# Redistribution of the first three chunks' convolution taps among PE, ACT/Pool and DVE, with the start-up schedules that follow from it

A Trainium2 kernel in raw Bass, reviewed for correctness before it was run.

## The reference

~~~python
import numpy as np
import jax
import jax.numpy as jnp
def _softmax(x, axis=-1):
    return jax.nn.softmax(x, axis=axis)
def _gelu(x):
    return jax.nn.gelu(x, approximate=True)
def _silu(x):
    return jax.nn.silu(x)
def _sigmoid(x):
    return jax.nn.sigmoid(x)
def _layernorm(x, axis=-1, eps=1e-05):
    m = jnp.mean(x, axis=axis, keepdims=True)
    v = jnp.var(x, axis=axis, keepdims=True)
    return (x - m) / jnp.sqrt(v + eps)
def _scatter_add(tgt, idx, src, axis=0):
    return tgt.at[idx].add(src)
def _segment_sum(src, seg, n):
    return jax.ops.segment_sum(src, seg, n)
kernel_name = 'mk_cond_resid_d2_seqx_r4_eb8187'
def setup_inputs(seed: int=0):
    np.random.seed(seed)
    _w = jnp.asarray
    def _rec_inputs():
        import jax
        import jax.numpy as jnp
        _rk = jax.random.key(seed)
        x = -0.0003929 + 0.9999 * jax.random.normal(jax.random.fold_in(_rk, 1), (16, 256, 256), jnp.float32)
        _lenS = 256 - jax.random.randint(jax.random.fold_in(_rk, 7), (16,), 0, max(1, 256 // 4) + 1, jnp.int32)
        _lenS2 = 256 - jax.random.randint(jax.random.fold_in(_rk, 8), (16,), 0, max(1, 256 // 4) + 1, jnp.int32)
        cond_1024 = 0.00061147 + 0.102565 * jax.random.normal(jax.random.fold_in(_rk, 11), (16, 256), jnp.float32)
        return (x, cond_1024)
    x, cond_1024 = _rec_inputs()
    def _L0_cond_setup():
        import jax, jax.numpy as jnp
        import numpy as np
        key = jax.random.key(seed)
        ks = jax.random.split(key, 8)
        B, L, D, N, K = (4, 1024, 256, 64, 4)
        return {'x': jax.random.normal(ks[0], (B, L, D), dtype=jnp.float32), 'conv_w': jax.random.normal(ks[1], (K, 1, D), dtype=jnp.float32) * 0.1, 'conv_b': jnp.zeros((D,), dtype=jnp.float32), 'Wp': jax.random.normal(ks[2], (D, 2 * N), dtype=jnp.float32) * (1.0 / np.sqrt(D)), 'bp': jnp.zeros((2 * N,), dtype=jnp.float32), 'Ws': jax.random.normal(ks[3], (D, N), dtype=jnp.float32) * (1.0 / np.sqrt(D)), 'bs': jnp.zeros((N,), dtype=jnp.float32), 'A_log': jax.random.normal(ks[4], (N,), dtype=jnp.float32) * 0.02, 'dt_log': jax.random.normal(ks[5], (N,), dtype=jnp.float32) * 0.02, 'Wo': jax.random.normal(ks[6], (N, D), dtype=jnp.float32) * (1.0 / np.sqrt(N)), 'bo': jnp.zeros((D,), dtype=jnp.float32)}
    _L0_cond_all = _L0_cond_setup()
    _L0_cond_in = {k: v for k, v in _L0_cond_all.items() if k in ('conv_b', 'Wp', 'bp', 'Ws', 'bs', 'A_log', 'dt_log', 'Wo', 'bo')}
    del _L0_cond_all
    def _L1_cond_setup():
        import jax, jax.numpy as jnp
        import numpy as np
        import math
        N, T, D, H = (128, 128, 256, 256)
        key = jax.random.key(seed)
        k1, k2, k3, k4 = jax.random.split(key, 4)
        x = jax.random.normal(k1, (N, T, D), dtype=jnp.float32)
        h0 = jax.random.normal(k2, (N, H), dtype=jnp.float32)
        Wx = jax.random.normal(k3, (D, H), dtype=jnp.float32) / math.sqrt(D)
        Wh = jax.random.normal(k4, (H, H), dtype=jnp.float32) / math.sqrt(H)
        b = jnp.zeros((H,), dtype=jnp.float32)
        return {'x': x, 'h0': h0, 'Wx': Wx, 'Wh': Wh, 'b': b}
    _L1_cond_all = _L1_cond_setup()
    _L1_cond_in = {k: v for k, v in _L1_cond_all.items() if k in ('Wx', 'Wh', 'b')}
    del _L1_cond_all
    return {'x': x, 'cond_1024': cond_1024, 'L0_cond_conv_b': _L0_cond_in['conv_b'], 'L0_cond_Wp': _L0_cond_in['Wp'], 'L0_cond_bp': _L0_cond_in['bp'], 'L0_cond_Ws': _L0_cond_in['Ws'], 'L0_cond_bs': _L0_cond_in['bs'], 'L0_cond_A_log': _L0_cond_in['A_log'], 'L0_cond_dt_log': _L0_cond_in['dt_log'], 'L0_cond_Wo': _L0_cond_in['Wo'], 'L0_cond_bo': _L0_cond_in['bo'], 'L1_cond_Wx': _L1_cond_in['Wx'], 'L1_cond_Wh': _L1_cond_in['Wh'], 'L1_cond_b': _L1_cond_in['b']}
def reference(x, cond_1024, L0_cond_conv_b, L0_cond_Wp, L0_cond_bp, L0_cond_Ws, L0_cond_bs, L0_cond_A_log, L0_cond_dt_log, L0_cond_Wo, L0_cond_bo, L1_cond_Wx, L1_cond_Wh, L1_cond_b):
    import jax
    import jax.numpy as jnp
    def _L0_cond_ref(x, conv_w, conv_b, Wp, bp, Ws, bs, A_log, dt_log, Wo, bo):
        import jax, jax.numpy as jnp
        import numpy as np
        B, L, D = x.shape
        K = conv_w.shape[0]
        N = Ws.shape[1]
        x_pad = jnp.pad(x, ((0, 0), (K - 1, 0), (0, 0)))
        conv = conv_b + sum((x_pad[:, k:k + L, :] * conv_w[k, 0] for k in range(K)))
        proj = conv @ Wp + bp
        B_t = jax.nn.softplus(proj[..., :N])
        C_t = jnp.tanh(proj[..., N:])
        u = x @ Ws + bs
        A = -jax.nn.softplus(A_log)
        dt = jax.nn.softplus(dt_log)
        decay = 1.0 + dt * A
        def step(state, inputs):
            u_t, b_t, c_t = inputs
            state = decay * state + dt * b_t * u_t
            return (state, c_t * state)
        init = jnp.zeros((B, N), dtype=x.dtype)
        xs = tuple((jnp.swapaxes(a, 0, 1) for a in (u, B_t, C_t)))
        _, ys = jax.lax.scan(step, init, xs, unroll=4)
        y = jnp.swapaxes(ys, 0, 1)
        return y @ Wo + bo
    def _L1_cond_ref(x, h0, Wx, Wh, b):
        import jax, jax.numpy as jnp
        import numpy as np
        import math
        N, T, D, H = (128, 128, 256, 256)
        xW = jnp.einsum('ntd,dh->nth', x, Wx) + b
        def step(h_prev, xw_t):
            h_next = jnp.tanh(h_prev @ Wh + xw_t)
            return (h_next, h_next)
        _, hs = jax.lax.scan(step, h0, jnp.swapaxes(xW, 0, 1))
        return jnp.swapaxes(hs, 0, 1)
    x = x + _L0_cond_ref(x, cond_1024[:, None, :], L0_cond_conv_b, L0_cond_Wp, L0_cond_bp, L0_cond_Ws, L0_cond_bs, L0_cond_A_log, L0_cond_dt_log, L0_cond_Wo, L0_cond_bo)
    x = x + _L1_cond_ref(x, cond_1024, L1_cond_Wx, L1_cond_Wh, L1_cond_b)
    return x
_drawn_inputs = setup_inputs
def setup_inputs(seed=0):
    import zlib
    import numpy as np
    out = dict(_drawn_inputs(seed))
    spreads = {'L0_cond_conv_b': (0.0, 0.1),
     'L0_cond_bp': (0.0, 0.1),
     'L0_cond_bs': (0.0, 0.1),
     'L0_cond_bo': (0.0, 0.1),
     'L1_cond_b': (0.0, 0.1)}
    factors = {'L0_cond_A_log': 22.436, 'L0_cond_dt_log': 8.0}
    for name, (base, spread) in spreads.items():
        noise = np.random.default_rng([zlib.crc32(name.encode()), seed]).standard_normal(out[name].shape)
        drawn = base * np.exp(spread * noise) if base else spread * noise
        out[name] = jnp.asarray(drawn.astype(out[name].dtype))
    for name, factor in factors.items():
        out[name] = (out[name] * factor).astype(out[name].dtype)
    return out
~~~

## The kernel before

This version passed the check below.

Parts that the change does not touch are left out, as marked.

~~~python
import concourse.bass as bass
from concourse import mybir
from contextlib import ExitStack
FP32 = mybir.dt.float32
BF16 = mybir.dt.bfloat16
ACT = mybir.ActivationFunctionType
ALU = mybir.AluOpType
SQUARE_SCALE = 0.5188665390014648
LOG1P = [(-0.042396362870931625, 0.8761447668075562), (-0.7386612892150879, 0.7267640233039856),
         (-1.2038626670837402, 0.11630015820264816), (0.5237411260604858, 0.29748833179473877)]
class Chunk:
    def __init__(self, lap, at):
        self.lap, self.at = lap, at
    def __add__(self, d):
        return Chunk(self.lap, self.at + d)
    def count(self, per_chunk, plus):
        v = per_chunk * self.at + plus
        return v if isinstance(self.lap, int) else self.lap * (4 * per_chunk) + v
    def laps(self, per_lap, plus=0):
        v = per_lap * (self.at // 4 + 1 + plus)
        return v if isinstance(self.lap, int) else self.lap * per_lap + v
    @property
    def slot(self):
        return self.at % 4
    @property
    def pair(self):
        return self.at % 2
def build(nc, x, cond, conv_b, Wp, bp, Ws, bs, A_log, dt_log, Wo, bo, Wx, Wh, b, out):
    B, L, D = x.shape
    N = Ws.shape[1]
    TAPS = B
    P = 128
    HALVES = D // P
    STEPS = 16
    COLS = STEPS * B
    CHUNKS = L // STEPS
    RING = 4
    HALO = (TAPS - 1) * B
    TILE_T = P // B
    TILES = COLS // P
    BH = B // 2
    POOL_TAPS = 8
    PE_TAPS = {0: (4, 6), 1: (4, 6), 2: (3, 3)}
    FIRST_POOL_TAPS = {1: (4, 4), 2: (5, 5)}
    FIRST_LOOPED, LAPS = 1, 3
    assert CHUNKS == FIRST_LOOPED + RING * LAPS + 3 and 2 * N == P and TILES == 2 and HALVES == 2
    ctx = ExitStack()
    with ctx:
        def sb(name, shape, dt=FP32):
            return ctx.enter_context(nc.sbuf_tensor(name, shape, dt))
        def sem(name):
            return ctx.enter_context(nc.semaphore(name))
        MOST = max(max(taps) for taps in PE_TAPS.values())
        Wp_sb = sb("Wp_sb", [P, HALVES, 2 * N])
        Ws_sb = sb("Ws_sb", [P, HALVES, N])
        Wx_sb = sb("Wx_sb", [P, HALVES, D])
        Wh_sb = sb("Wh_sb", [P, HALVES, D])
        Wh_rest = sb("Wh_rest", [P, HALVES, D])
        Wh_parts = sb("Wh_parts", [P, 3, HALVES, D], BF16)
        diagonals = sb("diagonals", [P, HALVES, MOST, P])
        Wo_bo = sb("Wo_bo", [N + 1, D])
        Wo_boT = sb("Wo_boT", [P, HALVES, N + 1])
        Wox = sb("Wox", [N + 1, D])
        b_row = sb("b_row", [N + 1, D])
        cond_rows = sb("cond_rows", [B + 1, D])
        bp_row = sb("bp_row", [1, 2 * N])
        n_rows = sb("n_rows", [3, N])
        columns = sb("columns", [P, HALVES * (TAPS + 1) + 4])
        taps = columns[:, 0:HALVES * (TAPS + 1)].rearrange("p (h k) -> p h k", h=HALVES)
        conv_bT = taps[:, :, TAPS]
        after = HALVES * (TAPS + 1)
        bp_col = columns[:, after:after + 1]
        bs_col = columns[:, after + 1:after + 2]
        logs = columns[:, after + 2:after + 4]
        warm = sb("warm", [P, len(LOG1P)])
        logs_abs = sb("logs_abs", [P, 2])
        logs_exp = sb("logs_exp", [P, 2])
        logs_squares = sb("logs_squares", [P, len(LOG1P), 2])
        logs_sp = sb("logs_sp", [P, 2])
        dt_A = sb("dt_A", [P, 1])
        decay = sb("decay", [P, 1])
        decays = sb("decays", [P, BH, STEPS])
        ident = sb("ident", [P, P])
        x_rows = sb("x_rows", [P, RING, TILES, D])
        x_again = sb("x_again", [P, RING, TILES, D])
        xT = sb("xT", [P, HALVES, HALO + RING * COLS])
        products = sb("products", [P, 4, COLS])
        pool_conv = sb("pool_conv", [P, 2, HALVES, COLS])
        conv = sb("conv", [P, 2, HALVES, COLS])
        z_abs = sb("z_abs", [P, BH, STEPS])
        z_exp = sb("z_exp", [P, BH, STEPS])
        z_squares = sb("z_squares", [P, len(LOG1P), BH, STEPS])
        z_relu = sb("z_relu", [P, BH, STEPS])
        shifts = sb("shifts", [P, len(LOG1P)])
        u_sb = sb("u_sb", [P, BH, STEPS])
        c_tanh = sb("c_tanh", [P, BH, STEPS])
        drive = sb("drive", [P, BH, STEPS])
        state = sb("state", [P, 2, BH, STEPS])
        yT = sb("yT", [N + 1, RING, COLS])
        hT = sb("hT", [P, RING, HALVES, COLS])
        h_rest = sb("h_rest", [P, 2, HALVES, B])
        h_last = sb("h_last", [P, 2, HALVES, B], BF16)
        out_rows = sb("out_rows", [P, RING, D])
        BANK = 512
        psum = ctx.enter_context(nc.psum_tensor("psum", [P, 8 * BANK], FP32))
        rec_ps = [psum[:, 2 * q * BANK:2 * (q + 1) * BANK].rearrange("p (m n) -> p m n", m=HALVES)
                  for q in range(2)]
        xt_ps, proj_ps, *out_ps = [psum[:, q * BANK:(q + 1) * BANK] for q in range(4, 8)]
        w_in = {n: sem("in_" + n) for n in ("Wp", "Ws", "Wx", "Wh", "Wo", "bo", "b", "cond", "conv_b", "vectors")}
        rows_in = [sem(f"rows_in{r}") for r in range(RING)]
        again_in = [sem(f"again_in{r}") for r in range(RING)]
        cleared = sem("cleared")
        ident_ready = sem("ident_ready")
        taps_ps_ready = sem("taps_ps_ready")
        vectors_ps_ready = sem("vectors_ps_ready")
        vectors_ready = sem("vectors_ready")
        shifts_ready = sem("shifts_ready")
        diagonals_ready = sem("diagonals_ready")
        diagonal_sums = sem("diagonal_sums")
        act_warm = sem("act_warm")
        taps_ready = sem("taps_ready")
        h0_ready = sem("h0_ready")
        WoT_ps_ready = sem("WoT_ps_ready")
        WoT_ready = sem("WoT_ready")
        Wox_ps_ready = sem("Wox_ps_ready")
        Wox_copied = sem("Wox_copied")
        Wox_ready = sem("Wox_ready")
        split = sem("split")
        consts = sem("consts")
        logs_act = sem("logs_act")
        xt_ps_ready = sem("xt_ps_ready")
        xt_ready = sem("xt_ready")
        halo_ready = sem("halo_ready")
        pool_step = sem("pool_step")
        product_ready = sem("product_ready")
        pool_base = [sem(f"pool_base{h}") for h in range(HALVES)]
        conv_step = [sem(f"conv_step{h}") for h in range(HALVES)]
        conv_ready = [sem(f"conv_ready{h}") for h in range(HALVES)]
        proj_ready = sem("proj_ready")
# ... lines 140 to 156 left out
        SPLITS = 4
        CLEARED = 4
        FIRST_AT = dict(project=3, transposes=0, evacuate=2, absolutes=5, exponential=6, squares={7: (0, 1), 8: (2, 3)},
                        relus=9, inputs=10, tanhs=11,
                        tail={7: (0,), 8: (1,), 9: (2,), 10: (3, 4), 11: (5, 6), 12: (7, 8), 13: (9,)})
        USUAL_AT = dict(project=0, transposes=4, evacuate=6, absolutes=2, exponential=3,
                        squares={4: (0,), 5: (1,), 6: (2,), 7: (3,)}, relus=8, inputs=9, tanhs=10,
                        tail={5: (0,), 6: (1,), 7: (2,), 8: (3,), 9: (4,), 10: (5,), 11: (6, 7), 12: (8, 9)})
        CARRIED = 7
        CHAIN = len(LOG1P) + 4
# ... lines 167 to 174 left out
        PRODUCTS = HALVES * POOL_TAPS
        SUMS = HALVES * (POOL_TAPS - 1)
        FIRST_SUMS = sum(FIRST_POOL_TAPS[1]) + sum(FIRST_POOL_TAPS[2])
        def is_early(c):
            return isinstance(c.lap, int) and c.at in FIRST_POOL_TAPS
        def sums_before(c, h, k):
            if is_early(c):
                first = sum(FIRST_POOL_TAPS[1]) * (c.at - 1) + sum(FIRST_POOL_TAPS[c.at][:h]) + k - PE_TAPS[c.at][h]
                return lambda plus: first + plus
            return lambda plus: (c + -3).count(SUMS, FIRST_SUMS + h * (POOL_TAPS - 1) + k - 1 + plus)
        def product_slot(c, h, k):
            return sums_before(Chunk(0, c.at), h, k)(0) % 4
        def dve_first(c, h):
            return PE_TAPS[c.at][h] + FIRST_POOL_TAPS[c.at][h] if is_early(c) else POOL_TAPS
        def dve_taps_before(c, h, k):
            steps = [TAPS - PE_TAPS[0][h]] + [TAPS - dve_first(Chunk(0, n), h) - 1 for n in FIRST_POOL_TAPS]
            if is_early(c):
                return sum(steps[:c.at]) + k - dve_first(c, h)
# ... lines 193 to 230 left out
        def _(pool):
# ... lines 232 to 253 left out
            for h in range(HALVES):
                n = max(PE_TAPS[c][h] for c in PE_TAPS)
                pool.tensor_tensor(diagonals[:, h, 0:n, :], ident[:, :].unsqueeze(1).broadcast_to([P, n, P]),
                                   taps[:, h, 0:n].unsqueeze(2).broadcast_to([P, n, P]),
# ... lines 258 to 262 left out
            pool.tensor_tensor(Wh_parts[:, 2, :, :], Wh_rest[:, :, :], Wh_parts[:, 1, :, :], ALU.subtract).then_inc(split, 1)
            for n in FIRST_POOL_TAPS:
                for h in range(HALVES):
                    for k in range(FIRST_POOL_TAPS[n][h]):
                        add_taps(Chunk(0, n), h, PE_TAPS[n][h] + k, PE_TAPS[n][h])
            def window(c, w):
                if exists(w, 3):
# ... lines 270 to 277 left out
        def _(act):
# ... lines 279 to 294 left out
                act.wait_ge(xt_ready, c.count(HALVES, h + 1))
                end = HALO + COLS * RING
                nc.scalar.activation(xT[:, h, 0:HALO], xT[:, h, end - HALO:end], ACT.Copy).then_inc(halo_ready, 1)
            def from_diagonals(n, h):
                act.wait_ge(diagonal_sums, n * HALVES + h + 1)
                nc.scalar.activation(pool_conv[:, n % 2, h, :], rec_ps[1][:, h, (n - 1) * COLS:n * COLS], ACT.Identity,
                                     bias=conv_bT[:, h:h + 1]).then_inc(pool_base[h], 1)
            def multiply(c, h, k):
                at = HALO + COLS * c.slot + (k - TAPS + 1) * B
                src = xT[:, h, at:at + COLS]
                weight = taps[:, h, k:k + 1]
                if k == 0:
                    act.wait_ge(xt_ready, c.count(HALVES, h + 1))
                    if c.slot == 0 and c.at >= RING:
                        act.wait_ge(halo_ready, c.laps(HALVES, -1))
                    act.wait_ge(conv_ready[h], c.count(1, -1))
                    nc.scalar.activation(pool_conv[:, c.pair, h, :], src, ACT.Identity, scale=weight,
                                         bias=conv_bT[:, h:h + 1]).then_inc(pool_base[h], 1)
                    return
                if is_early(c) and k == PE_TAPS[c.at][h]:
                    act.wait_ge(xt_ready, c.count(HALVES, h + 1))
                if not (c.at == 1 and is_early(c) and sums_before(c, h, k)(0) < 4):
                    act.wait_ge(pool_step, sums_before(c, h, k)(-3))
                nc.scalar.activation(products[:, product_slot(c, h, k), :], src, ACT.Copy,
                                     scale=weight).then_inc(product_ready, 1)
            FIRST_PRODUCTS = [(n, h, PE_TAPS[n][h] + k) for n in FIRST_POOL_TAPS for h in range(HALVES)
                              for k in range(FIRST_POOL_TAPS[n][h])]
            FIRST_PRODUCTS += [(3, i // POOL_TAPS, i % POOL_TAPS) for i in range(PRODUCTS - CARRIED)]
            def multiply_first(first, end):
                for n, h, k in FIRST_PRODUCTS[first:end]:
                    multiply(Chunk(0, n), h, k)
            def absolutes(c):
                act.wait_ge(proj_ready, c.count(1, 1))
                if c.at >= 1:
                    act.wait_ge(y_ready, c.count(2, 0))
                for half, rows in packed:
                    nc.scalar.activation(z_abs[rows, :, :], unpacked(proj_ps[0:N, 0:COLS], half), ACT.Abs,
                                         bias=bp_col[0:N, :]).then_inc(abs_ready, 1)
            def exponential(c):
                act.wait_ge(abs_ready, c.count(2, 2))
                nc.scalar.activation(z_exp[:, :, :], z_abs[:, :, :], ACT.Exp, scale=-1.0).then_inc(exp_ready, 1)
            def squares(c, factors):
                if 0 in factors:
                    act.wait_ge(exp_ready, c.count(1, 1))
                for i in factors:
                    nc.scalar.activation(z_squares[:, i, :, :], z_exp[:, :, :], ACT.Square, scale=SQUARE_SCALE,
                                         bias=shifts[:, i:i + 1]).then_inc(squares_ready, 1)
            def relus(c):
                for half, rows in packed:
                    nc.scalar.activation(z_relu[rows, :, :], unpacked(proj_ps[0:N, 0:COLS], half), ACT.Relu,
                                         bias=bp_col[0:N, :]).then_inc(relu_ready, 1)
            def inputs(c):
                for half, rows in packed:
                    nc.scalar.activation(u_sb[rows, :, :], unpacked(proj_ps[0:N, COLS:2 * COLS], half),
                                         ACT.Identity, bias=bs_col[0:N, :]).then_inc(u_ready, 1)
            def tanhs(c):
                for half, rows in packed:
                    last = nc.scalar.activation(c_tanh[rows, :, :], unpacked(proj_ps[N:P, 0:COLS], half),
                                                ACT.Tanh, bias=bp_col[N:P, :])
                    last.then_inc(tanh_ready, 1)
            evacuate(Chunk(0, 0), 0)
            evacuate(Chunk(0, 0), 1)
            act.wait_ge(taps_ready, 1)
            nc.scalar.activation(hT[:, RING - 1, :, COLS - B:COLS], taps[:, :, 0:TAPS], ACT.Copy).then_inc(h_ready, 1)
            evacuate(Chunk(0, 1), 0)
            evacuate(Chunk(0, 1), 1)
            act.wait_ge(vectors_ps_ready, 1)
            nc.scalar.activation(columns[:, after:], out_ps[1][:, 0:4], ACT.Copy).then_inc(vectors_ready, 1)
            act.wait_ge(vectors_ready, 1)
            nc.scalar.activation(logs_abs[:, :], logs, ACT.Abs).then_inc(logs_act, 1)
            act.wait_ge(logs_act, 1)
            nc.scalar.activation(logs_exp[:, :], logs_abs[:, :], ACT.Exp, scale=-1.0).then_inc(logs_act, 1)
            act.wait_ge(logs_act, 2)
            for i in range(len(LOG1P)):
                nc.scalar.activation(logs_squares[:, i, :], logs_exp[:, :], ACT.Square, scale=SQUARE_SCALE,
                                     bias=shifts[:, i:i + 1]).then_inc(logs_act, 1)
            act.wait_ge(WoT_ps_ready, 1)
            nc.scalar.activation(Wo_boT[:, :, :], out_ps[1][:, 4:4 + HALVES * (N + 1)].rearrange("p (k n) -> p k n", k=HALVES),
                                 ACT.Copy).then_inc(WoT_ready, 1)
            inputs(Chunk(0, 0))
            act.wait_ge(w_in["Wh"], 16)
            nc.scalar.activation(Wh_parts[:, 0, :, :], Wh_sb[:, :, :], ACT.Copy).then_inc(split, 1)
            multiply_first(0, 4)
            act.wait_ge(split, 2)
            nc.scalar.activation(Wh_parts[:, 1, :, :], Wh_rest[:, :, :], ACT.Copy).then_inc(split, 1)
            from_diagonals(1, 0)
            absolutes(Chunk(0, 0))
            exponential(Chunk(0, 0))
            squares(Chunk(0, 0), (0, 1, 2, 3))
            relus(Chunk(0, 0))
            multiply_first(4, 5)
            from_diagonals(1, 1)
            evacuate(Chunk(0, 2), 0)
            evacuate(Chunk(0, 2), 1)
            tanhs(Chunk(0, 0))
            multiply_first(5, 8)
            act.wait_ge(Wox_ps_ready, 1)
            nc.scalar.activation(Wox[:, :], out_ps[0][0:N + 1, 0:D], ACT.Copy).then_inc(Wox_copied, 1)
            multiply_first(8, 10)
            from_diagonals(2, 0)
            multiply_first(10, 11)
            from_diagonals(2, 1)
            multiply_first(11, 12)
            FIRST_PRODUCTS_AT = [2, 2, 1, 1, 1, 1, 1, 1, 1, 1, 1, 1, 1, 0, 0, 0]
            BEFORE = 12
            assert BEFORE + sum(FIRST_PRODUCTS_AT) == len(FIRST_PRODUCTS)
            def window(c, w):
                for s in range(STEPS):
                    act.wait_ge(mm_ready, c.count(STEPS, s + 1))
                    cols = slice(s * B, (s + 1) * B)
                    nc.scalar.activation(hT[:, c.slot, :, cols], rec_ps[c.pair][:, :, cols], ACT.Tanh).then_inc(h_ready, 1)
                    at = FIRST_AT if w == 0 else USUAL_AT
                    if exists(w, 1):
                        n = c + 1
                        if s == at["absolutes"]:
                            absolutes(n)
                        if s == at["exponential"]:
                            exponential(n)
                        squares(n, at["squares"].get(s, ()))
                        if s == at["relus"]:
                            relus(n)
                        if s == at["inputs"]:
                            inputs(n)
                        if s == at["tanhs"]:
                            tanhs(n)
                    if w == 0:
                        multiply_first(BEFORE + sum(FIRST_PRODUCTS_AT[:s]), BEFORE + sum(FIRST_PRODUCTS_AT[:s + 1]))
                    elif exists(w, 2) and s < CARRIED - 1:
                        for i in range(PRODUCTS - CARRIED + (s + 1 if s else 0), PRODUCTS - CARRIED + s + 2):
                            multiply(c + 2, i // POOL_TAPS, i % POOL_TAPS)
                    if exists(w, 3):
                        if s - at["evacuate"] in (0, 1):
                            evacuate(c + 3, s - at["evacuate"])
                        if w != 0 and s >= CARRIED:
                            multiply(c + 3, (s - CARRIED) // POOL_TAPS, (s - CARRIED) % POOL_TAPS)
                        if (c + 3).slot == RING - 1 and s in (14, 15):
                            history(c + 3, s - 14)
                    if exists(w, -1) and s == 11:
                        store(c + -1, 1)
                    if exists(w, -1) and s == 1:
                        store(c + -1, 0)
            windows(act, window)
            store(Chunk(0, CHUNKS - 1), 0)
            store(Chunk(0, CHUNKS - 1), 1)
        @block.tensor
        def _(pe):
            def transposes(c, j):
                if j == 0:
                    pe.wait_ge(rows_in[c.slot], c.laps(16 * TILES))
                    if c.at >= 1:
                        pe.wait_ge(xt_ready, c.count(HALVES, 0))
                for h in range(HALVES):
                    last = nc.tensor.transpose(xt_ps[:, h * COLS + j * P:h * COLS + (j + 1) * P],
                                               x_rows[:, c.slot, j, h * P:(h + 1) * P], ident[:, :])
                if j == TILES - 1:
                    last.then_inc(xt_ps_ready, 1)
            def xT_of(c, h):
                first = HALO + COLS * c.slot
                return xT[:, h, first:first + COLS]
            def diagonal_taps(n, h):
                pe.wait_ge(diagonals_ready, h + 1)
                pe.wait_ge(xt_ready, n * HALVES + h + 1)
                if n > 1:
                    pe.wait_ge(pool_base[h], n - 1)
                sums = out_ps[0][:, h * COLS:(h + 1) * COLS] if n == 0 else rec_ps[1][:, h, (n - 1) * COLS:n * COLS]
                for k in reversed(range(PE_TAPS[n][h])):
                    back = (TAPS - 1 - k) * B
                    first = back if n == 0 else 0
                    at = HALO + n * COLS - back
                    last = nc.tensor.matmul(sums[:, first:], diagonals[:, h, k, :], xT[:, h, at + first:at + COLS],
                                            start=k == PE_TAPS[n][h] - 1, stop=k == 0, skip_group_check=True)
                last.then_inc(diagonal_sums, 1)
            def inputs(c, k):
                if k == 0 and c.at >= 1:
                    pe.wait_ge(tanh_ready, c.count(2, 0))
                pe.wait_ge(xt_ready, c.count(HALVES, k + 1))
                nc.tensor.matmul(proj_ps[0:N, COLS:2 * COLS], Ws_sb[:, k, :], xT_of(c, k),
                                 start=k == 0, stop=k == HALVES - 1)
            def project(c, k):
                if k == 0 and c.at == 0 and isinstance(c.lap, int):
                    pe.wait_ge(u_ready, 2)
                pe.wait_ge(conv_ready[k], c.count(1, 1))
                last = nc.tensor.matmul(proj_ps[:, 0:COLS], Wp_sb[:, k, :], conv[:, c.pair, k, :],
                                        start=k == 0, stop=k == HALVES - 1)
                if k == HALVES - 1:
                    last.then_inc(proj_ready, 1)
            ALL, MAIN, REST = slice(0, 256), slice(0, 216), slice(216, 256)
            def drive_x(c, m, k, cols=ALL, start=None):
                if c.at == 1 and isinstance(c.lap, int) and k == 0:
                    pe.wait_ge(pool_base[m], 2)
                nc.tensor.matmul(rec_ps[c.pair][:, m, cols], Wx_sb[:, k, m * P:(m + 1) * P], xT_of(c, k)[:, cols],
                                 start=k == 0 if start is None else start, stop=False, skip_group_check=True)
            def drive_y(c, m):
                if m == 0:
                    pe.wait_ge(y_ready, c.count(2, 2))
                nc.tensor.matmul(rec_ps[c.pair][:, m, 0:COLS], Wox[:, m * P:(m + 1) * P], yT[:, c.slot, :],
                                 start=False, stop=False, skip_group_check=True)
            def out_y(c, j, cols=ALL):
                nc.tensor.matmul(out_ps[j][:, cols], yT[:, c.slot, j * P:(j + 1) * P], Wo_bo[:, cols],
# ... lines 494 to 579 left out
            DRIVE_X_AT = (6, 7, 8, 9)
# ... lines 581 to 628 left out
        def _(dve):
# ... lines 630 to 648 left out
            def add_diagonal(h):
                first = (TAPS - PE_TAPS[0][h]) * B
                acc = conv[:, 0, h, first:COLS]
                dve.wait_ge(diagonal_sums, HALVES)
                dve.wait_ge(conv_step[h], TAPS - PE_TAPS[0][h])
                nc.vector.tensor_tensor(acc, out_ps[0][:, h * COLS + first:(h + 1) * COLS], acc,
                                        ALU.add).then_inc(conv_ready[h], 1)
# ... lines 656 to 659 left out
                weight = taps[:, h, k:k + 1]
                if k == dve_first(c, h):
                    if c.slot == 0 and c.at >= RING:
                        dve.wait_ge(halo_ready, c.laps(HALVES, -1))
                    dve.wait_ge(pool_step, sums_before(c, h, k - 1)(1))
                    so_far = pool_conv[:, c.pair, h, :]
                else:
                    dve.wait_ge(conv_step[h], dve_taps_before(c, h, k))
                    so_far = acc
                ins = nc.vector.scalar_tensor_tensor(out=acc, in0=src, scalar=weight, in1=so_far,
                                                     op0=ALU.mult, op1=ALU.add)
                ins.then_inc(conv_ready[h] if k == TAPS - 1 else conv_step[h], 1)
            def tail(c, i):
                n = len(LOG1P)
                s_now, s_old = state[:, c.pair, :, :], state[:, 1 - c.pair, :, :]
                if 0 < i <= CHAIN:
                    dve.wait_ge(tail_step, c.count(CHAIN, i))
                if i < n:
                    dve.wait_ge(squares_ready, c.count(n, i + 1))
                    so_far = drive if i else z_exp
                    nc.vector.scalar_tensor_tensor(out=drive[:, :, :], in0=z_squares[:, i, :, :], scalar=LOG1P[i][1],
                                                   in1=so_far[:, :, :], op0=ALU.add, op1=ALU.mult).then_inc(tail_step, 1)
                elif i == n:
                    dve.wait_ge(relu_ready, c.count(2, 2))
                    nc.vector.tensor_tensor(drive[:, :, :], drive[:, :, :], z_relu[:, :, :], ALU.add).then_inc(tail_step, 1)
                elif i == n + 1:
                    dve.wait_ge(u_ready, c.count(2, 2))
                    nc.vector.tensor_tensor(drive[:, :, :], drive[:, :, :], u_sb[:, :, :], ALU.mult).then_inc(tail_step, 1)
                elif i == n + 2:
                    nc.vector.scalar_tensor_tensor(out=drive[:, :, 0], in0=s_old[:, :, STEPS - 1], scalar=decay[:, :],
                                                   in1=drive[:, :, 0], op0=ALU.mult, op1=ALU.add).then_inc(tail_step, 1)
                elif i == n + 3:
                    nc.vector.tensor_tensor_scan(s_now.rearrange("p b t -> p (b t)"),
                                                 decays[:, :, :].rearrange("p b t -> p (b t)"),
                                                 drive[:, :, :].rearrange("p b t -> p (b t)"),
                                                 0.0, ALU.mult, ALU.add).then_inc(tail_step, 1)
                else:
                    half = i - CHAIN
                    rows = packed[half][1]
                    if half == 0:
                        dve.wait_ge(tanh_ready, c.count(2, 2))
                    nc.vector.scalar_tensor_tensor(out=unpacked(yT[0:N, c.slot, :], half), in0=c_tanh[rows, :, :],
                                                   scalar=logs_sp[rows, 1:2], in1=s_now[rows, :, :],
                                                   op0=ALU.mult, op1=ALU.mult).then_inc(y_ready, 1)
            TAIL = CHAIN + 2
            def state_parts(g, h, q):
                dve.wait_ge(h_ready, g)
                rest = h_rest[:, q, :, :]
                nc.vector.tensor_tensor(rest, h, h.bitcast(BF16)[:, :, 1::2], ALU.subtract).then_inc(rest_ready, 1)
                dve.wait_ge(rest_ready, g)
                nc.vector.tensor_tensor(h_last[:, q, :, :], rest, rest.bitcast(BF16)[:, :, 1::2],
                                        ALU.subtract).then_inc(last_ready, 1)
            def add_x(c, j):
                k = 2 * c.pair + j
                dve.wait_ge(out_ps_ready, c.count(TILES, j + 1))
                if j == 0:
                    dve.wait_ge(again_in[c.slot], c.laps(16 * TILES))
                dve.wait_ge(stored[k], stores_before(c))
                nc.vector.tensor_tensor(out_rows[:, k, :], out_ps[j][:, 0:D], x_again[:, c.slot, j, :],
                                        ALU.add).then_inc(out_ready, 1)
            dve.wait_ge(taps_ready, 1)
            dve.wait_ge(cleared, CLEARED)
            n_factors = len(LOG1P)
            def set_up(i):
                if i:
                    dve.wait_ge(consts, i)
                if i < n_factors:
                    dve.wait_ge(logs_act, i + 3)
                    so_far = logs_sp if i else logs_exp
                    ins = nc.vector.scalar_tensor_tensor(out=logs_sp[:, :], in0=logs_squares[:, i, :], scalar=LOG1P[i][1],
                                                         in1=so_far[:, :], op0=ALU.add, op1=ALU.mult)
                elif i == n_factors:
                    ins = nc.vector.scalar_tensor_tensor(out=logs_sp[:, :], in0=logs, scalar=0.0, in1=logs_sp[:, :],
                                                         op0=ALU.max, op1=ALU.add)
                elif i == n_factors + 1:
                    ins = nc.vector.tensor_tensor(dt_A[:, :], logs_sp[:, 0:1], logs_sp[:, 1:2], ALU.mult)
                elif i == n_factors + 2:
                    ins = nc.vector.tensor_scalar(decay[:, :], dt_A[:, :], -1.0, 1.0, ALU.mult, ALU.add)
                elif i == n_factors + 3:
                    ins = nc.vector.tensor_scalar(decays[:, :, :], decays[:, :, :], decay[:, :], None, ALU.mult)
                ins.then_inc(consts, 1)
            SET_UP = n_factors + 4
            for k in reversed(range(min(PE_TAPS[0]), TAPS)):
                for h in range(HALVES):
                    if k >= PE_TAPS[0][h]:
                        first_taps(h, k)
            for h in reversed(range(HALVES)):
                add_diagonal(h)
            dve.wait_ge(vectors_ready, 1)
            for i in range(SET_UP):
                set_up(i)
            dve.wait_ge(consts, SET_UP)
            state_parts(1, hT[:, RING - 1, :, COLS - B:COLS], 0)
            a, b_taps, c_taps, d_taps = [[(n, h, k) for k in range(dve_first(Chunk(0, n), h), TAPS)]
                                         for n in FIRST_POOL_TAPS for h in range(HALVES)]
            FIRST_TAPS = a + b_taps + c_taps[:3]
            for i in range(5):
                FIRST_TAPS += [c_taps[3 + i], d_taps[i]]
            FIRST_TAPS += d_taps[5:]
            IN_TAIL = 4
            FIRST_TAPS_AT = [9, 2, 2, 2, 1, 1, 2, 2, 1, 1, 1, 1, 1, 1, 0, 2, 1]
            assert sum(FIRST_TAPS_AT) == len(FIRST_TAPS)
            for i in range(TAIL):
                tail(Chunk(0, 0), i)
                if 1 <= i <= IN_TAIL:
                    taps_of(Chunk(0, 1), *FIRST_TAPS[i - 1][1:])
            dve.wait_ge(Wox_copied, 1)
            dve.wait_ge(w_in["b"], 16)
            nc.vector.tensor_tensor(Wox[N:N + 1, :], Wox[N:N + 1, :], b_row[N:N + 1, :], ALU.add).then_inc(Wox_ready, 1)
            for n, h, k in FIRST_TAPS[IN_TAIL:FIRST_TAPS_AT[0]]:
                taps_of(Chunk(0, n), h, k)
            TAPS_AT = [(1, 0)] * 7 + [(0, 1)] * 5 + [(0, 0), (0, 1), (1, 1), (0, 1)]
            assert [sum(n[h] for n in TAPS_AT) for h in range(HALVES)] == [TAPS - POOL_TAPS] * HALVES
            def window(c, w):
                tap = [POOL_TAPS] * HALVES
                for s in range(STEPS):
                    state_parts(c.count(STEPS, s + 2), hT[:, c.slot, :, s * B:(s + 1) * B], (s + 1) % 2)
                    steps_of_tail = (FIRST_AT if w == 0 else USUAL_AT)["tail"].get(s, ()) if exists(w, 1) else ()
                    for i in steps_of_tail[:1]:
                        tail(c + 1, i)
                    if w == 0:
                        for n, h, k in FIRST_TAPS[sum(FIRST_TAPS_AT[:s + 1]):sum(FIRST_TAPS_AT[:s + 2])]:
                            taps_of(Chunk(0, n), h, k)
                    elif exists(w, 2):
                        for h in range(HALVES):
                            for _ in range(TAPS_AT[s][h]):
                                taps_of(c + 2, h, tap[h])
                                tap[h] += 1
                    for i in steps_of_tail[1:]:
                        tail(c + 1, i)
                    if exists(w, -1) and s == 4:
                        add_x(c + -1, 1)
                    if s == (15 if w == 0 else 13):
                        add_x(c, 0)
            windows(dve, window)
            add_x(Chunk(0, CHUNKS - 1), 1)
def kernel(x, cond_1024, L0_cond_conv_b, L0_cond_Wp, L0_cond_bp, L0_cond_Ws, L0_cond_bs, L0_cond_A_log,
           L0_cond_dt_log, L0_cond_Wo, L0_cond_bo, L1_cond_Wx, L1_cond_Wh, L1_cond_b):
    import numpy as np
    import concourse.bacc as bacc
    from concourse.bass_utils import run_bass_kernel_spmd
    given = dict(x=x, cond=cond_1024, conv_b=L0_cond_conv_b, Wp=L0_cond_Wp, bp=L0_cond_bp, Ws=L0_cond_Ws,
                 bs=L0_cond_bs, A_log=L0_cond_A_log, dt_log=L0_cond_dt_log, Wo=L0_cond_Wo, bo=L0_cond_bo,
                 Wx=L1_cond_Wx, Wh=L1_cond_Wh, b=L1_cond_b)
    nc = bacc.Bacc("TRN2", target_bir_lowering=False, num_devices=1)
    arrays, args = {}, {}
    for name, a in given.items():
        a = np.ascontiguousarray(a)
        arrays[f"in_{name}"] = a
        args[name] = nc.dram_tensor(f"in_{name}", a.shape, mybir.dt.from_np(a.dtype), kind="ExternalInput").ap()
    args["out"] = nc.dram_tensor("out_dram", x.shape, FP32, kind="ExternalOutput").ap()
    build(nc, **args)
    r = run_bass_kernel_spmd(nc, [arrays], core_ids=[0])
    return r.results[0]["out_dram"]
~~~

## The change

The 16-tap convolution of the first chunks is shared between diagonal matmuls on PE, ACT products summed on Pool, and fused multiply-adds on DVE. The change cuts the PE share of half 1 from six taps to four in chunks 0 and 1, and the Pool share of chunk 1, half 0 from four taps to two. DVE takes the remainder. The static lists that interleave ACT products and DVE taps with the first recurrence window are rebalanced, so that each product or tap is issued when its inputs can be ready.

~~~diff
--- before.py
+++ after.py
@@ -39,10 +39,10 @@
     TILE_T = P // B
     TILES = COLS // P
     BH = B // 2
     POOL_TAPS = 8
-    PE_TAPS = {0: (4, 6), 1: (4, 6), 2: (3, 3)}
-    FIRST_POOL_TAPS = {1: (4, 4), 2: (5, 5)}
+    PE_TAPS = {0: (4, 4), 1: (4, 4), 2: (3, 3)}
+    FIRST_POOL_TAPS = {1: (2, 4), 2: (5, 5)}
     FIRST_LOOPED, LAPS = 1, 3
     assert CHUNKS == FIRST_LOOPED + RING * LAPS + 3 and 2 * N == P and TILES == 2 and HALVES == 2
     ctx = ExitStack()
     with ctx:
@@ -386,17 +386,17 @@
             from_diagonals(1, 1)
             evacuate(Chunk(0, 2), 0)
             evacuate(Chunk(0, 2), 1)
             tanhs(Chunk(0, 0))
-            multiply_first(5, 8)
+            multiply_first(5, 7)
             act.wait_ge(Wox_ps_ready, 1)
             nc.scalar.activation(Wox[:, :], out_ps[0][0:N + 1, 0:D], ACT.Copy).then_inc(Wox_copied, 1)
-            multiply_first(8, 10)
+            multiply_first(7, 10)
             from_diagonals(2, 0)
             multiply_first(10, 11)
             from_diagonals(2, 1)
             multiply_first(11, 12)
-            FIRST_PRODUCTS_AT = [2, 2, 1, 1, 1, 1, 1, 1, 1, 1, 1, 1, 1, 0, 0, 0]
+            FIRST_PRODUCTS_AT = [2, 2, 0, 1, 1, 1, 1, 1, 1, 1, 1, 1, 0, 0, 0, 0]
             BEFORE = 12
             assert BEFORE + sum(FIRST_PRODUCTS_AT) == len(FIRST_PRODUCTS)
             def window(c, w):
                 for s in range(STEPS):
@@ -751,14 +751,14 @@
             dve.wait_ge(consts, SET_UP)
             state_parts(1, hT[:, RING - 1, :, COLS - B:COLS], 0)
             a, b_taps, c_taps, d_taps = [[(n, h, k) for k in range(dve_first(Chunk(0, n), h), TAPS)]
                                          for n in FIRST_POOL_TAPS for h in range(HALVES)]
-            FIRST_TAPS = a + b_taps + c_taps[:3]
-            for i in range(5):
-                FIRST_TAPS += [c_taps[3 + i], d_taps[i]]
-            FIRST_TAPS += d_taps[5:]
+            FIRST_TAPS = a + b_taps + c_taps[:1]
+            for i in range(7):
+                FIRST_TAPS += [c_taps[1 + i], d_taps[i]]
+            FIRST_TAPS += d_taps[7:]
             IN_TAIL = 4
-            FIRST_TAPS_AT = [9, 2, 2, 2, 1, 1, 2, 2, 1, 1, 1, 1, 1, 1, 0, 2, 1]
+            FIRST_TAPS_AT = [11, 2, 2, 2, 2, 2, 2, 2, 1, 1, 1, 1, 1, 1, 0, 2, 1]
             assert sum(FIRST_TAPS_AT) == len(FIRST_TAPS)
             for i in range(TAIL):
                 tail(Chunk(0, 0), i)
                 if 1 <= i <= IN_TAIL:
~~~

## The check

The check is the build for the chip, then a run in the instruction-level simulator with its race detector on. The run must end, and the outputs must be finite and agree with the reference within bounds. The ways it can end:

A. it passes
B. a data race: two accesses to the same memory (SBUF, PSUM or DRAM) that nothing orders, a PSUM bank conflict among them
C. a semaphore race: a wait that different increments can meet, or an increment or clear that is not ordered with a wait and can change what the wait sees
D. deadlock or hang: instructions wait on each other for ever, whether the build finds the cycle, the simulator stops, or the run times out
E. NaN or inf turns up in an output or on the way
F. wrong values: finite, but they differ from the reference by more than the check allows
G. a read of memory that was never written or still holds another tile's data, or an access out of bounds
H. the build refuses the kernel: no space, an operand or instruction that the hardware rules do not allow, or a check of the builder such as low-precision accumulation
I. the chip stops the program with an error

## The review, before the run

**Coverage of the taps.** Chunk 0 has PE taps 0–3 and DVE taps 4–15 in both halves. Chunk 1, half 0 has PE 0–3, Pool 4–5, DVE 6–15. Chunk 1, half 1 has PE 0–3, Pool 4–7, DVE 8–15. Chunk 2 is unchanged at 0–2, 3–7, 8–15. Every tap occurs once.

**List lengths.** `FIRST_PRODUCTS` holds 6 + 10 + 9 = 25 entries, and `BEFORE` 12 plus 13 makes 25. `FIRST_TAPS` holds 10 + 8 + 8 + 8 = 34. The new `FIRST_TAPS_AT` sums to 34 over 17 places. Both asserts hold, and the merge loop drops no tap.

**`products` ring and `pool_step`.** Product i waits for `pool_step` ≥ i−3, and products 0–3 are exempt.
- Product 4 needs 1, which is a half 0 sum. `from_diagonals(1, 0)` has already supplied its base.
- `multiply_first(5, 7)` needs up to 3. Sum 2 is (1,1,4) and needs `pool_base[1]` ≥ 1, given by the earlier `from_diagonals(1, 1)`.
- `multiply_first(7, 10)` needs up to 6, the last chunk 1 sum. All its products are already issued.
- Product 10 needs 7, and sum 6 is (2,0,3), which needs chunk 2's base. `from_diagonals(2, 0)` stands directly before it.
- Product 11 needs 8, and product 15 in window 0, s=1 needs 12. Sum 11 needs `pool_base[1]` ≥ 2, given before the window.

`FIRST_SUMS` becomes 16, so chunk 3 continues at sum 16 in slot 0. A lap adds 56, which is 0 mod 4, so slots stay constant in the loop.

**Chunk 3 on ACT.** Product 16 is (3,0,0) and now falls in s=3. It waits for `xt_ready` ≥ 7. `evacuate` of half 0 is issued at s=2, after that step's products, and the zero at s=2 keeps the order sound. It also needs `conv_ready[0]` ≥ 2, and the ten `a` taps end before the window. Product 24, (3,1,0), falls in s=11 and needs `conv_ready[1]` ≥ 2, which DVE gives at s=3.

**DVE counts.** `conv_step` reaches 12 in both halves after chunk 0. `steps` gives 12, 9, 7 and 12, 7, 7, matching the issued increments. First taps wait for `pool_step` of 2, 6, 11 and 16. Products 1, 5, 10 and 15 are issued early enough for each. Reads of `xT` are ordered through these waits, because ACT waits for `xt_ready` at each early product group's first tap.

**Reuse of `conv` and `pool_conv`.** Chunk 2 writes `conv` pair 0 from s=3, long after `tail(Chunk(0, 0), …)`, whose inputs follow `project` of chunk 0. The chunk 3 base in `pool_conv` pair 1 waits for `conv_ready`. The last six `a` taps follow the `tanh_ready` wait, so `project` of chunk 1 still follows ACT's reads of `proj_ps`.

**PSUM.** For chunk 0 the starting matmul is k=3 and covers columns 192–255. `add_diagonal` reads exactly those columns in both halves. The Trainium skill's page "PSUM — Partial Sum Buffer" says a starting matmul clears flags over the whole bank but no data. The halves' groups are issued one after the other, and DVE waits for both. The `rec_ps[1]` ordering through `pool_base` is unchanged.

**Least trusted place.** `project` of chunk 1, half 1 has lost a step of slack. The last `b_taps` entry is index 17 and moves from DVE's s=2 to s=3, after the tanh of step 3. A PE wait for it before step 3's matmuls finish would deadlock. The PE window is not shown. `project=3` with `absolutes=5`, the separate `k` argument, and the `(0, 1)` pattern used for `evacuate` point to half 1 at s=4. By then PE has already released step 3, wherever in step 4 the call stands. For chunk 2, `conv_ready[0]` moves to s=14 and `conv_ready[1]` stays at s=15. Both come before the next window's projections need them.

**Numerics and space.** The taps only change engine, still in fp32. `diagonals` shrinks to four blocks per half, and Pool fills all four.

Chances: A 0.90, B 0.02, C 0.01, D 0.045, E 0.003, F 0.01, G 0.005, H 0.005, I 0.002.

Forecast: A.

## The result

The version passed the check.

## An earlier try

An earlier version of this change deadlocked:

~~~text
DeadlockException: Deadlock detected!
simulate(): machine quiescent with 52 timeline(s) still parked — deadlock:
  core 0 I-105: parked on SemWait { wait: SyncWait { sync_type: semaphore, id: 163, ant_name: Some("out_ready"), wait_mode: sem_ge_reg, wait_value: None, wait_reg: Some("SP_tmp_102") }, receive_overhead_ns: 0 }
  core 0 I-1844: parked on DeviceAcquire { device: Engine { engine: PE, component: WAIT_STAGE }, role: OTHER, parts: DeviceParts { mask: 65535, mode: 0 } }
  core 0 I-1844: parked on SemWait { wait: SyncWait { sync_type: semaphore, id: 159, ant_name: Some("h_ready"), wait_mode: sem_ge_imm, wait_value: Some(5), wait_reg: None }, receive_overhead_ns: 29 }
  core 0 I-1845: parked on DeviceAcquire { device: Engine { engine: PE, component: WAIT_STAGE }, role: OTHER, parts: DeviceParts { mask: 65535, mode: 0 } }
  core 0 I-1846: parked on DeviceAcquire { device: Engine { engine: PE, component: WAIT_STAGE }, role: OTHER, parts: DeviceParts { mask: 65535, mode: 0 } }
  core 0 I-1847: parked on DeviceAcquire { device: Engine { engine: PE, component: WAIT_STAGE }, role: OTHER, parts: DeviceParts { mask: 65535, mode: 0 } }
[cut]
~~~

From that version to this one:

~~~diff
--- before.py
+++ after.py
@@ -389,19 +389,19 @@
             tanhs(Chunk(0, 0))
             multiply_first(5, 7)
             act.wait_ge(Wox_ps_ready, 1)
             nc.scalar.activation(Wox[:, :], out_ps[0][0:N + 1, 0:D], ACT.Copy).then_inc(Wox_copied, 1)
             multiply_first(7, 10)
             from_diagonals(2, 0)
             multiply_first(10, 11)
             from_diagonals(2, 1)
             multiply_first(11, 12)
-            FIRST_PRODUCTS_AT = [2, 2, 1, 1, 1, 1, 1, 1, 1, 1, 1, 0, 0, 0, 0, 0]
+            FIRST_PRODUCTS_AT = [2, 2, 0, 1, 1, 1, 1, 1, 1, 1, 1, 1, 0, 0, 0, 0]
             BEFORE = 12
             assert BEFORE + sum(FIRST_PRODUCTS_AT) == len(FIRST_PRODUCTS)
             def window(c, w):
                 for s in range(STEPS):
                     act.wait_ge(mm_ready, c.count(STEPS, s + 1))
                     cols = slice(s * B, (s + 1) * B)
                     nc.scalar.activation(hT[:, c.slot, :, cols], rec_ps[c.pair][:, :, cols], ACT.Tanh).then_inc(h_ready, 1)
                     at = FIRST_AT if w == 0 else USUAL_AT
                     if exists(w, 1):
~~~

## Which parts matter

Each of these was run through the same check:

- the change without its part at lines 43 to 44 (from `PE_TAPS = {0: (4, 6), 1: (4, 6), 2: (3, 3)}`) of the kernel before: was refused by the build ("AssertionError:  /   line 811, in kernel: build(nc, **args) /   line 277, in build: @block.scalar")
- the change without its part at lines 390 to 393 (from `multiply_first(5, 8)`) of the kernel before: passed the check
- the change without its part at lines 398 to 398 (from `FIRST_PRODUCTS_AT = [2, 2, 1, 1, 1, 1, 1, 1, 1, 1, 1, 1, 1, 0, 0, 0]`) of the kernel before: was refused by the build ("AssertionError:  /   line 811, in kernel: build(nc, **args) /   line 277, in build: @block.scalar")

## Why

**The deadlock in the earlier try, and the zero that removes it.** The change takes two entries out of chunk 1's part of `FIRST_PRODUCTS`, which falls from 27 entries to 25. Chunk 3's first entry, (3, 0, 0), therefore moves from index 18 to index 16.

With `BEFORE = 12`, the entries `2, 2` cover indices 12–15 in steps 0 and 1. The earlier try had `1` for s=2, so index 16 fell there. Its call is `multiply(Chunk(0, 3), 0, 0)`, whose `k == 0` branch begins with `act.wait_ge(xt_ready, c.count(HALVES, h + 1))`. That is 2·3 + 1 = 7.

In code order the waiter comes first: `multiply_first(...)` under `if w == 0:`. The holder comes after it in the same step: `evacuate(c + 3, s - at["evacuate"])`, which starts at `evacuate=2`. Both are on ACT. ACT would thus wait for an increment that stands later in its own stream.

The body of `evacuate` is left out. The two calls per chunk and the `HALVES` scaling of the waits support the reading that it increments `xt_ready`. The log fits. `h_ready` has one initial increment and one per step, so it stands at 4 after step 2's tanh, and PE is parked on 5. ACT's own parked line is not in the printed part of the log.

The passing version differs in two list entries: a zero in place of the one at s=2, and a one in place of the zero at s=11, which keeps the sum. Each chunk 3 entry thus falls one step later, and (3, 0, 0) moves to s=3, after the half 0 evacuation at s=2. In the kernel before, index 18 fell in s=4, two steps after that evacuation.

**The list lengths.** Leaving out either the tap split or the new `FIRST_PRODUCTS_AT` ended in an AssertionError under `@block.scalar`. This fits `assert BEFORE + sum(FIRST_PRODUCTS_AT) == len(FIRST_PRODUCTS)`: 12 + 13 = 25 against 27 in one case, and 12 + 15 = 27 against 25 in the other. The earlier try's list also sums to 13, so it passed this assert and still hung.

**The ring of four products.** Half 1 of chunk 1 now starts at sum 2, not sum 4. Product 6 waits for `pool_step` ≥ 3, so it needs sum 2, whose base comes from `from_diagonals(1, 1)`. That call stands before `multiply_first(5, 7)`. Had `multiply_first(4, 5)` above it been widened to reach product 6, ACT would have waited for its own later instructions: first for `xt_ready` ≥ 5, which by the same reading comes from `evacuate(Chunk(0, 2), 0)`, and then through Pool for `from_diagonals(1, 1)` (not run).

**The split around the `Wox` copy.** The version that kept `multiply_first(5, 8)` and `(8, 10)` passed. Product 7 needs only sums 0–3, whose products and bases are already issued, so either side of the copy is correct. This part of the change is not needed for the check.

**The DVE list.** `FIRST_TAPS` has 10 + 8 + 8 + 8 = 34 entries, and the new counts sum to 34. The last `b_taps` entry is index 17 and is issued at s=3, behind `state_parts` with `h_ready` ≥ 5. In the kernel before it was index 13, at s=2. PE's use of chunk 1, half 1 must therefore not block step 3's matmuls. The PE window is left out, and the pass shows that it does not. No run reverts the DVE part alone.

**Values.** Taps 0–15 appear once in each half of each early chunk. `add_diagonal` starts at column (16 − 4)·16 = 192, where the starting matmul (k = 3) also starts. Both follow `PE_TAPS`.

The runs do not settle how much slack the other waits have, or whether the new split is faster.

## On a chip

The simulator pass says nothing of the change's speed on a chip; the Trainium skill's page "TensorE: Matmul & The Clock Gate" ties the PE clock to recent activity, and this version gives PE fewer matmuls at the start. The ordering discussed here comes from semaphores and program order in the code, which do not rest on the simulator's timing, but no chip run is shown.

## The review in hindsight

The forecast A was right. The deciding step was: "`evacuate` of half 0 is issued at s=2, after that step's products, and the zero at s=2 keeps the order sound." It indexed (3, 0, 0) as product 16, took its wait to be `xt_ready` ≥ 7, and compared its place with the `evacuate` call below it in the same step. The earlier try, with a one at that place, shows that the whole outcome hung on this.

The ranking was less good. The review named `project` of chunk 1, half 1 as the least trusted place, on the sound ground that the last `b_taps` entry moved to s=3. The visible lines, however, held a place with a margin of one list entry, and the review gave it one sentence. It did not spell out that a one there makes ACT wait on itself.

The review treated the split around the `Wox` copy only through its ring waits. The run without that part agrees: both splits satisfy them.

## What to carry to other kernels

When a static interleave list gains or loses entries, work out again at which step each later entry falls, and compare every entry's first wait with the position of its producer in the same engine's stream. An assert on the list's total does not see such a shift: the try that deadlocked and the version that passed have the same sum. Where consumer and producer share a loop step on one in-order engine, read which stands first in the body.
